# A change to a kernel

A Trainium2 kernel in raw Bass. Each change is traced through the code before it is run; then its result is given, and at the end why.

## The inputs

From the reference program:

~~~python
kernel_name = 'mk_lm_tower_d1_tok_ids768_r4_4f48ef'
~~~

The reference program's inputs, by name, type and shape:

~~~text
x: int32 [8, 512]
fside_BS_values: float32 [8, 512]
L0_tok_word_emb: float32 [25426, 192]
L0_tok_tok_type_emb: float32 [2, 192]
L0_tok_pos_emb: float32 [512, 192]
L0_tok_promoter_k: float32 [25426, 64]
L0_tok_promoter_W: float32 [64, 192]
L0_tok_promoter_b: float32 [192]
L0_tok_co_exp_k: float32 [25426, 64]
L0_tok_co_exp_W: float32 [64, 192]
L0_tok_co_exp_b: float32 [192]
L0_tok_gene_family_k: float32 [25426, 64]
L0_tok_gene_family_W: float32 [64, 192]
L0_tok_gene_family_b: float32 [192]
L0_tok_peca_grn_k: float32 [25426, 64]
L0_tok_peca_grn_W: float32 [64, 192]
L0_tok_peca_grn_b: float32 [192]
L0_tok_cat_fc_W: float32 [961, 192]
L0_tok_cat_fc_b: float32 [192]
L0_tok_cat_ln_g: float32 [192]
L0_tok_cat_ln_b: float32 [192]
L0_tok_cat_proj_W: float32 [192, 192]
L0_tok_cat_proj_b: float32 [192]
L0_tok_ln_g: float32 [192]
L0_tok_ln_b: float32 [192]
L0_tok_homologous_index: int32 [25426]
L0_attn_qkv_weight: float32 [576, 192]
L0_attn_qkv_bias: float32 [576]
L0_attn_proj_weight: float32 [192, 192]
L0_attn_proj_bias: float32 [192]
L0_ffn_ln_gamma: float32 [192]
L0_ffn_ln_beta: float32 [192]
L0_ffn_router_w: float32 [192, 8]
L0_ffn_w1: float32 [8, 192, 768]
L0_ffn_w2: float32 [8, 768, 192]
~~~

## The kernel

This version passes the check below. Parts that the changes do not touch are left out, as marked.

~~~python
from contextlib import ExitStack
import concourse.bass as bass
from concourse import mybir
F32 = mybir.dt.float32
BF16 = mybir.dt.bfloat16
I32 = mybir.dt.int32
ALU = mybir.AluOpType
ACT = mybir.ActivationFunctionType
AX = mybir.AxisListType
ds = bass.ds
P = 128
NB, S = 8, 512
TPB = S // P
NT = NB * TPB
H = 192
# ... lines 16 to 20 left out
E, FF = 8, 768
# ... lines 22 to 35 left out
C_ID, C_TRI, C_ONE, C_LOW, C_CAP, C_F, C_I, C_PAD, C_TOK = 0, 128, 256, 384, 448, 456, 528, 600, 601
C_PADTOK = C_TOK + NT
C_END = C_PADTOK + 1
def after(eng, sem, n):
    if not isinstance(n, int) or n > 0:
        eng.wait_ge(sem, n)
# ... lines 42 to 50 left out
def build_program(nc, a, out_ext):
    ctx = ExitStack()
    with ctx:
# ... lines 54 to 60 left out
        const = sb("const", [P, C_END])
        ident = const[:, C_ID:C_ID + P]
        identb = sb("identb", [P, P], BF16)
        eps = sb("eps", [P, 2])
        lnp = sb("lnp", [P, 6, H])
# ... lines 66 to 76 left out
        def part(n):
            nonlocal at
            at += n
            return big[:, at - n:at]
        KS = part(2 * NH * S // 2).bitcast(BF16).rearrange("p (b h s) -> p b h s", b=2, h=NH)
        QS = part(2 * NH * S // 2).bitcast(BF16).rearrange("p (b h s) -> p b h s", b=2, h=NH)
        PT = part(2 * HG * S).rearrange("p (b h s) -> p b h s", b=2, h=HG)
        VV = part(2 * TPB * NH * 32).rearrange("p (b t h d) -> p b t h d", b=2, t=TPB, h=NH)
        xs = part(2 * 2 * S).rearrange("p (b k s) -> p b k s", b=2, k=2)
        at = NH * S
        G = part(4 * 512).rearrange("p (b n) -> p b n", b=4)
        GT = part(2 * 512).rearrange("p (b n) -> p b n", b=2)
        c1 = part(2 * H).rearrange("p (b n) -> p b n", b=2)
        u = part(2 * H).rearrange("p (b n) -> p b n", b=2)
        ex = part(2 * H).rearrange("p (b n) -> p b n", b=2)
        sg = part(2 * H).rearrange("p (b n) -> p b n", b=2)
        den = part(2 * H).rearrange("p (b n) -> p b n", b=2)
        q = part(2 * H).rearrange("p (b n) -> p b n", b=2)
        qT = part(2 * 2 * P).rearrange("p (b k n) -> p b k n", b=2, k=2)
        emb = part(2 * H).rearrange("p (b n) -> p b n", b=2)
        c2 = part(2 * H).rearrange("p (b n) -> p b n", b=2)
        xn = part(2 * H).rearrange("p (b n) -> p b n", b=2)
        wc = part(NTAB * 2 * H).rearrange("p (i k n) -> p i k n", i=NTAB, k=2)
        wkT = part(2 * NTAB * DK).rearrange("p (k i n) -> p k i n", k=2, i=NTAB)
        bk = part(2 * NTAB).rearrange("p (k i) -> p k i", k=2)
        fcb = part(H)
        ids = part(4).bitcast(I32)
        hid = part(4).bitcast(I32)
# ... lines 105 to 121 left out
        ps = ctx.enter_context(nc.psum_tensor("ps", [P, 8, 512], F32))
# ... lines 123 to 149 left out
        def a_sync(e):
            e.dma_start(const[:, :], a["const"]).then_inc(s_const, 16)
# ... lines 152 to 268 left out
        def a_act(e):
            e.preload_act_table_set("natural_log_exp_and_others")
            e.dma_start(lnp[:, :, :], a["lnp"]).then_inc(s_wvec, 16)
# ... lines 272 to 326 left out
        def a_dve(e):
            e.wait_ge(s_fused, 5)
            e.tensor_tensor(wfc[64:65, 3, :], ps[64:65, 4, 0:H], fcb[64:65, :], ALU.add).then_inc(s_wfc, 1)
# ... lines 330 to 332 left out
            def step(i, k):
                t1, t2, t3, t4, t5 = (tile_of(i, k, lag) for lag in (2, 3, 4, 5, 7))
                t6, t7, t8 = (tile_of(i, k, lag) for lag in (8, 9, 10))
                if t4:
# ... lines 337 to 339 left out
                    e.tensor_tensor(q[:, tk % 2, :], u[:, tk % 2, :], ex[:, tk % 2, :], ALU.mult).then_inc(q_ready, 1)
# ... lines 341 to 344 left out
                if t6:
# ... lines 346 to 348 left out
                    e.scalar_tensor_tensor(c2[:, p, :], emb[:, p, :], mv[:, 1, p, 0:1], lnp[:, 2, :],
                                           ALU.subtract, ALU.mult).then_inc(c2_done, 1)
                if t1:
                    mean_var(e, 0, t1[1] % 2, t1[2])
                if t6:
# ... lines 354 to 356 left out
                    e.scalar_tensor_tensor(hall[:, ds(s, 1), :].rearrange("p a n -> p (a n)"), c2[:, tk % 2, :],
                                           rstd[:, 1, tk % 2:tk % 2 + 1], lnp[:, 3, :], ALU.mult, ALU.add).then_inc(h_ready, 1)
                if t1:
# ... lines 360 to 362 left out
                    e.scalar_tensor_tensor(c1[:, p, :], ps[:, 2 + p, 0:H], mv[:, 0, p, 0:1], lnp[:, 0, :],
                                           ALU.subtract, ALU.mult).then_inc(c1_done, 1)
# ... lines 365 to 368 left out
                if t2:
# ... lines 370 to 374 left out
                    e.scalar_tensor_tensor(u[:, p, :], c1[:, p, :], rstd[:, 0, p:p + 1], lnp[:, 1, :],
                                           ALU.mult, ALU.add).then_inc(u_ready, 1)
                if t6:
                    mean_var(e, 2, t6[1] % 2, t6[2])
                if t5:
                    ti, tk, s = t5
                    e.wait_ge(pj_done, s + 1)
                    e.tensor_tensor(emb[:, tk % 2, :], ps[:, 5 + tk % 2, 0:H], pos[:, tk, :], ALU.add).then_inc(emb_ready, 1)
                if t3:
                    ti, tk, s = t3
                    e.wait_ge(e_ready, s + 1)
                    e.tensor_scalar(den[:, tk % 2, :], ex[:, tk % 2, :], 1e18, 1.0, ALU.min, ALU.add).then_inc(den_ready, 1)
# ... lines 387 to 390 left out
                if t7:
# ... lines 392 to 396 left out
                    e.tensor_scalar(xn[:, p, :], hall[:, ds(s, 1), :].rearrange("p a n -> p (a n)"), mv[:, 2, p, 0:1],
                                    rstd[:, 2, p:p + 1], ALU.subtract, ALU.mult).then_inc(x_ready, 1)
# ... lines 399 to 408 left out
        def smoothing(e):
# ... lines 410 to 413 left out
            e.tensor_scalar(lw, lw, -(1.0 - ALPHA), None, ALU.mult).then_inc(cs_dve, 1)
            e.wait_ge(cs_dve, 3)
            e.scalar_tensor_tensor(z, lg, ALPHA, lw, ALU.mult, ALU.add).then_inc(cs_dve, 1)
# ... lines 417 to 420 left out
            e.scalar_tensor_tensor(d2, p2, 2.0, v, ALU.mult, ALU.subtract).then_inc(cs_dve, 1)
            e.wait_ge(cs_dve, 7)
            e.tensor_tensor(up, d1, d2, ALU.is_gt).then_inc(cs_dve, 1)
            e.wait_ge(cs_dve, 8)
            e.scalar_tensor_tensor(cs, up, 1.0, p2, ALU.add, ALU.mult).then_inc(cs_dve, 1)
            e.wait_ge(cs_dve, 9)
            e.reciprocal(ics, cs).then_inc(cs_dve, 1)
            for kt in range(2):
                e.tensor_scalar(wqkv[0:HC, kt, :], wqkv[0:HC, kt, :], cs[:, kt:kt + 1], None, ALU.mult).then_inc(w_scaled, 1)
# ... lines 430 to 441 left out
        def room_part(n):
            nonlocal at
# ... lines 444 to 447 left out
        xf = room_part(2 * TPB * H).rearrange("p (b t n) -> p b t n", b=2, t=TPB)
# ... lines 449 to 451 left out
        def rpart(n):
            nonlocal at2
# ... lines 454 to 457 left out
        c5 = rpart(2 * H).rearrange("p (b n) -> p b n", b=2)
        entry = rpart(2 * TPB * 2 * 2).rearrange("p (b t a n) -> p b t a n", b=2, t=TPB, a=2)
        sel = rpart(2 * TPB * E).rearrange("p (b t n) -> p b t n", b=2, t=TPB)
        cum = rpart(2 * E).rearrange("p (b n) -> p b n", b=2)
        bsel = rpart(E)
        above = rpart(TPB * E * E)
        equal = rpart(TPB * E * E)
        probs, dif, rk, first, second, slot, tmp, tmp2 = (
# ... lines 466 to 476 left out
        R = 23
# ... lines 478 to 502 left out
        hs_ready, res_ready, res_out, xhat_ready = sem("hs_ready"), sem("residual_ready"), sem("residual_stored"), sem("xhat_ready")
        c5_done, xff_ready = sem("c5_done"), sem("xff_ready")
        xt4_done, xt4_ready, lg_done = sem("xff_turned"), sem("xff_turned_ready"), sem("logits_done")
        route, rexp, rank_done, slots_ready = sem("routing_steps"), sem("routing_exp_done"), sem("rank_done"), sem("slots_ready")
# ... lines 507 to 510 left out
        SB = 3
        S1, S2, PVB, MISC = 0, SB, 6, 7
# ... lines 513 to 521 left out
        p2_done, exp_done, pv_done, pvs_ready = sem("p2_done"), sem("exp_done"), sem("pv_done"), sem("pvs_ready")
        sum_log, rsum_ready = sem("sum_log_done"), sem("reciprocal_sums_ready")
        shf_done, ot_ready, h2_ready = sem("sums_spread"), sem("ot_ready"), sem("h2_ready")
        op_done = [sem(f"out_proj_done{k}") for k in range(2)]
        def batch_of(i, kb, lag):
            i, kb = i + (kb - lag) // 2, (kb - lag) % 2
            if isinstance(i, int) and not 0 <= 2 * i + kb < NB:
                return None
            return i, kb, 2 * i + kb
        def group_of(i, m, lag):
            i, m = i + (m - lag) // 6, (m - lag) % 6
            if isinstance(i, int) and not 0 <= 6 * i + m < NB * NG:
                return None
            return i, m, 6 * i + m
        def upto(n, most):
            return max(0, min(n, most)) if isinstance(n, int) else n
        def qk_job(e, i, kb, b, m, free):
            e.wait_ge(xs_ready, 2 * b + 2)
            free()
            e.matmul(ps[:, MISC, :], wqkv[0:HC, 0, P * m:P * m + P], xs[0:HC, kb, 0, :], start=True, stop=False)
            e.matmul(ps[:, MISC, :], wqkv[0:HC + 1, 1, P * m:P * m + P], xs[0:HC + 1, kb, 1, :],
                     start=False, stop=True).then_inc(qk_done, 1)
        def v_job(e, i, kb, b, jj, free):
            free()
            for t in range(2):
                sl = slice(P * (2 * jj + t), P * (2 * jj + t) + P)
                e.matmul(ps[:, MISC, H * t:H * t + H], xs[0:HC, kb, 0, sl], wqkv[0:HC, 0, 2 * H:3 * H], start=True, stop=False)
                m = e.matmul(ps[:, MISC, H * t:H * t + H], xs[0:HC + 1, kb, 1, sl], wqkv[0:HC + 1, 1, 2 * H:3 * H],
                             start=False, stop=True)
            m.then_inc(v_done, 1)
        def b_steps(e, step):
            pipeline(e, NB // 2, 2, 4, step, 2)
        def b_pe(e):
            e.wait_ge(w_scaled, 2)
            e.wait_ge(b_fill, 3)
            e.wait_ge(s_identb, 1)
            def p1(n, m, x):
                kb, g, h, qt = m // 3, m % 3, x // TPB, x % TPB
                after(e, max_done, NS * n + x + 1 - SB)
                e.matmul(ps[:, S1 + (NS * m + x) % SB, :], QS[0:QROWS, kb, HG * g + h, P * qt:P * qt + P],
                         KS[0:QROWS, kb, HG * g + h, :], start=True, stop=True).then_inc(p1_done, 1)
            def p2(n, m, x):
                kb, kt, h = m // 3, x // HG, HG * (m % 3) + x % HG
                after(e, exp_done, NS * n + x + 1 - SB)
                e.matmul(ps[:, S2 + (NS * m + x) % SB, :], KS[0:QROWS + NEG, kb, h, P * kt:P * kt + P],
                         QS[0:QROWS + NEG, kb, h, :], start=True, stop=True).then_inc(p2_done, 1)
            def pv(n, m, kt):
                kb, g = m // 3, m % 3
                e.wait_ge(exp_done, NS * n + HG * kt + HG)
                if kt == 0:
                    after(e, pvs_ready, n)
                for h in range(HG):
                    mm = e.matmul(ps[32 * h:32 * h + 32, PVB, :], VV[:, kb, kt, HG * g + h, :], PT[:, kt % 2, h, :],
                                  start=kt == 0, stop=kt == TPB - 1)
                mm.then_inc(pv_done, 1)
            def turn(rt, hf):
                _, p, b = rt
                e.wait_ge(xff_ready, 2 * b + hf + 1)
                for t in range(2):
                    for kt in range(2):
                        m = e.transpose(ps[0:HC, MISC, P * (2 * t + kt):P * (2 * t + kt) + P],
                                        xf[:, p, 2 * hf + t, HC * kt:HC * kt + HC], ident)
                m.then_inc(xt4_done, 1)
            def logits(rt):
                e.wait_ge(xt4_ready, 2 * rt[2] + 2)
                for t in range(TPB):
                    for kt in range(2):
                        m = e.matmul(ps[:, MISC, E * t:E * t + E], xfT[0:HC, t, kt, :], wr[:, kt, :], start=kt == 0, stop=kt == 1)
                m.then_inc(lg_done, 1)
            def ranks(rt):
                _, p, b = rt
                one = const[:, C_ONE:C_ONE + P]
                e.wait_ge(route, R * b + R_SEL)
                e.matmul(ps[:, MISC, 0:TPB * E], const[:, C_TRI:C_TRI + P],
                         sel[:, p, :, :].rearrange("p t n -> p (t n)"), start=True, stop=False)
# ... lines 597 to 605 stand in the diff
                rt = batch_of(i, kb, 4)
                had = lambda lag: upto(b + 1 - lag, NB)
                pending = [(qk_copied, 6 * had(0)), (v_ready, 2 * had(0)), (nmt_ready, upto(3 * b - 1, NB * NG)),
                           (h2_ready, 2 * had(2))]
                if isinstance(i, int):
                    pending += [(xt4_ready, 2 * had(4)), (route, R * (had(4) - 1) + R_SLOT)]
                else:
                    pending = [(h2_ready, 2 * had(2))]
                def free():
                    for which, n in pending:
                        after(e, which, n)
                def job(which, n):
                    pending[:] = [(which, n)]
                for g in range(3):
                    cur, neg, old, last = (group_of(i, 3 * kb + g, lag) for lag in (3, 4, 5, 6))
                    if att and g == 0:
                        e.wait_ge(stack_in[att[1]], 192 * (att[0] + 1))
                    if att and g == 2:
                        e.wait_ge(v_ready, 2 * att[2] + 2)
                    if old:
                        e.wait_ge(neg_in[old[1] % 2], 32 * (3 * old[0] + old[1] // 2 + 1))
                    for k in range(8):
                        if cur:
                            p1(cur[2], cur[1], 2 * k)
                        if old:
                            p2(old[2], old[1], 2 * k)
                        if cur:
                            p1(cur[2], cur[1], 2 * k + 1)
                        if old:
                            p2(old[2], old[1], 2 * k + 1)
                        if k == 1 and last:
                            pv(last[2], last[1], 3)
                        if k in (3, 5, 7) and old:
                            pv(old[2], old[1], k // 2 - 1)
                        if k == 2 and neg:
                            ng, nm = neg[2], neg[1]
                            e.wait_ge(np_ready, ng + 1)
                            free()
                            for t in range(TPB):
                                mm = e.transpose(ps[0:2 * HG, MISC, 0:S // 2].bitcast(BF16)[:, P * t:P * t + P],
                                                 npt[:, nm % 2, t, :], identb[:, :])
                            mm.then_inc(nt_done, 1)
                            job(nmt_ready, ng + 1)
                        if rt and g == 0 and k in (1, 3):
                            free()
                            turn(rt, k // 2)
                            job(xt4_ready, 2 * rt[2] + k // 2 + 1)
                        if nxt:
                            if g == 0 and k in (4, 5, 6):
                                qk_job(e, *nxt, k - 4, free)
                                job(qk_copied, 6 * nxt[2] + 2 * (k - 3))
                            if g == 2 and k in (3, 4):
                                v_job(e, *nxt, k - 3, free)
                                job(v_ready, 2 * nxt[2] + k - 2)
                        if rt and g == 0 and k == 7:
                            free()
                            logits(rt)
                            job(route, R * rt[2] + R_DIF)
                        if rt and g == 2 and k == 0:
                            free()
                            ranks(rt)
                            job(route, R * rt[2] + R_SLOT)
                        if prv and g == 2 and k in (5, 7):
                            jj = (k - 5) // 2
                            pi, pk, pb = prv
                            e.wait_ge(ot_ready, 3 * pb + 3)
                            free()
                            for t in range(2):
                                sl = slice(P * (2 * jj + t), P * (2 * jj + t) + P)
                                for gg in range(NG):
                                    mm = e.matmul(ps[:, MISC, H * t:H * t + H], OT[:, pk, gg, sl], wo[:, gg, :],
                                                  start=gg == 0, stop=gg == NG - 1)
                            mm.then_inc(op_done[pk], 1)
                            job(h2_ready, 2 * pb + jj + 1)
            b_steps(e, step)
            e.wait_ge(route, R * NB)
            e.matmul(ps[:, PVB, 0:E], const[:, C_ONE:C_ONE + P], cum[:, NB % 2, :], start=True, stop=True).then_inc(cnt_done, 1)
        def qk_evac(e, m, i, kb):
# ... lines 684 to 687 left out
            e.activation(qk32[:, p, :], ps[:, MISC, :], ACT.Copy).then_inc(qk_copied, 1)
# ... lines 689 to 693 left out
            e.activation(parts[:, p, 0, :], ps[:, MISC, :], ACT.Copy).then_inc(qk_copied, 1)
        def v_evac(e, jj, kb, x, used):
            e.wait_ge(v_done, x + 1)
            after(e, pv_done, used)
            e.activation(VV[:, kb, 2 * jj:2 * jj + 2, :, 0:HD],
                         ps[:, MISC, 0:2 * H].rearrange("p (t h d) -> p t h d", t=2, h=NH), ACT.Copy).then_inc(v_ready, 1)
        def b_act(e):
# ... lines 701 to 706 left out
            def route_act(g, k, i, kb, nm, rt):
                if rt and g == 0 and k in (1, 3):
                    hf = k // 2
                    e.wait_ge(xt4_done, 2 * rt[2] + hf + 1)
                    after(e, lg_done, rt[2])
                    e.activation(xfT[0:HC, 2 * hf:2 * hf + 2, :, :],
                                 ps[0:HC, MISC, :].rearrange("p (t k n) -> p t k n", t=2, k=2), ACT.Copy).then_inc(xt4_ready, 1)
                if nm and g == 0 and k == 7:
                    norm(0, nm[2])
                if rt and g == 1 and k == 1:
                    e.wait_ge(route, R * rt[2] + R_DIF)
                    e.activation(probs[:, :, :], dif[:, :, :], ACT.Exp).then_inc(rexp, 1)
                if nm and g == 1 and k in (4, 5):
                    b = nm[2]
                    e.wait_ge(aff_ready[0], 2 * b + 2)
                    after(e, xhat_ready, TPB * b)
# ... lines 723 to 730 left out
                    for t in range(2 * (k - 6), 2 * (k - 6) + 2):
                        x = hall[:, ds(TPB * b + t, 1), :].rearrange("p a n -> p (a n)")
                        e.activation(x, x, ACT.Identity, bias=nmr[:, 0, t:t + 1], scale=rp1[:, t:t + 1]).then_inc(res_ready, 1)
                if nm and g == 2 and k == 1:
                    norm(1, nm[2])
                if nm and g == 2 and k in (6, 7):
                    ni, p, b = nm
                    e.wait_ge(aff_ready[1], b + 1)
                    after(e, x_out[p], 16 * ni)
                    after(e, xt4_done, 2 * (b - 1))
                    for t in range(2 * (k - 6), 2 * (k - 6) + 2):
                        e.activation(xf[:, p, t, :], hs[:, t, :], ACT.Identity, bias=nmr[:, 1, t:t + 1],
                                     scale=rs4[:, 1, t:t + 1]).then_inc(xhat_ready, 1)
            def step(i, kb):
                nxt, nm, rt = batch_of(i, kb, 0), batch_of(i, kb, 3), batch_of(i, kb, 4)
                for g in range(3):
                    neg, old, last = (group_of(i, 3 * kb + g, lag) for lag in (4, 5, 6))
                    for k in range(8):
                        if old:
                            n, m = old[2], old[1]
                            for x in (2 * k, 2 * k + 1):
                                kt, h = x // HG, x % HG
                                e.wait_ge(p2_done, NS * n + x + 1)
                                if h == 0:
                                    after(e, pv_done, 4 * n + kt - 1)
                                e.activation(PT[:, kt % 2, h, :], ps[:, S2 + (NS * m + x) % SB, :],
                                             ACT.Exp, scale=SCALE).then_inc(exp_done, 1)
                        if k == 1 and last:
                            e.wait_ge(pv_done, 4 * last[2] + 4)
                            after(e, ot_ready, last[2])
                            e.activation(pvs[:, :], ps[:, PVB, :], ACT.Copy).then_inc(pvs_ready, 1)
                        if k == 2 and neg:
                            e.wait_ge(nt_done, neg[2] + 1)
                            after(e, neg_in[neg[1] % 2], 32 * (3 * neg[0] + neg[1] // 2))
                            e.activation(nmT[:, neg[1] % 2, :], ps[0:2 * HG, MISC, 0:S // 2].bitcast(BF16),
                                         ACT.Copy).then_inc(nmt_ready, 1)
                        if k == 3 and last:
                            if isinstance(i, int) and last[2] == 0:
                                e.wait_ge(c_pad, 64)
                            e.wait_ge(shf_done, last[2] + 1)
                            e.activation(sums[:, :], sums[:, :], ACT.Ln).then_inc(sum_log, 1)
                            e.wait_ge(sum_log, last[2] + 1)
                            e.activation(rsum[:, :], sums[:, :], ACT.Exp, scale=-1.0).then_inc(rsum_ready, 1)
                        if k == 3 and neg:
                            e.wait_ge(nmt_ready, neg[2] + 1)
                            nk, ng = neg[1] // 3, neg[1] % 3
                            for pt in range(NEG):
                                e.dma_start(QS[QROWS + pt:QROWS + pt + 1, nk, HG * ng:HG * ng + HG, :],
                                            nmT[HG * pt:HG * pt + HG, neg[1] % 2, :]).then_inc(neg_in[neg[1] % 2], 16)
                        if nxt:
                            if g == 0 and k in (4, 5, 6):
                                qk_evac(e, k - 4, nxt[0], nxt[1])
                            if g == 2 and k in (3, 4):
                                v_evac(e, k - 3, nxt[1], 2 * nxt[2] + k - 3, 4 * NG * (nxt[2] - 1))
                        route_act(g, k, i, kb, nm, rt)
            b_steps(e, step)
        def split(e, i, kb, m):
            x = 6 * i + 3 * kb + m
            p = (3 * kb + m) % 2
            e.wait_ge(qk_copied, 2 * x + 2)
            after(e, parts_ready, x)
            e.tensor_tensor(rest[:, :], qk32[:, p, :], parts[:, p, 0, :], ALU.subtract).then_inc(rest_done, 1)
            e.wait_ge(rest_done, x + 1)
            gate(e)
            e.tensor_copy(parts[:, p, 1, :], rest[:, :]).then_inc(mid_done, 1)
            e.wait_ge(mid_done, x + 1)
            e.tensor_tensor(parts[:, p, 2, :], rest[:, :], parts[:, p, 1, :], ALU.subtract).then_inc(parts_ready, 1)
        def b_pool(e):
            e.memset(VV[:, :, :, :, HD:32], 1.0).then_inc(b_fill, 1)
            e.wait_ge(b_fill, 1)
            e.memset(KS[QROWS:QROWS + NEG, :, :, :], 1.0).then_inc(b_fill, 1)
            e.wait_ge(b_fill, 2)
            e.memset(xs[HC:HC + 1, :, 1, :], 1.0).then_inc(b_fill, 1)
            e.wait_ge(b_fill, 3)
            e.memset(zero, 0.0).then_inc(c_zero, 1)
            e.wait_ge(c_zero, 1)
# ... lines 807 to 818 stand in the diff
                        e.wait_ge(c_pad, 64)
                    for t in range(TPB):
                        for x in range(2):
                            e.indirect_dma_start(out=lists, out_offset=bass.IndirectOffsetOnAxis(ap=slots[:, rt[1], t, x:x + 1], axis=0),
                                                 in_=entry[:, rt[1], t, x, :], in_offset=None).then_inc(scat[rt[1]], 16)
            b_steps(e, step)
        def b_sync(e):
            def stacks(i, kb):
                if not isinstance(i, int) or i > 0:
                    after(e, stack_in[kb], 192 * i)
                    gate(e)
                for m in range(3):
                    x = 6 * i + 3 * kb + m
                    e.wait_ge(parts_ready, x + 1)
                    gate(e)
                    e.dma_start(qkd[kb, m], parts[:, (3 * kb + m) % 2, :, :]).then_inc(stored[m], 16)
                for m in range(3):
                    e.wait_ge(stored[m], 16 * (2 * i + kb + 1))
                    gate(e)
                after(e, p2_done, NS * NG * (2 * i + kb - 1))
                gate(e)
                rows = qkd[kb].rearrange("m p j s -> (m p) j s")
                for which, dst, prt in ((0, QS, QPARTS), (1, KS, KPARTS)):
                    src = rows[H * which:H * which + H].rearrange("(h d) j s -> d h j s", h=NH)
                    for j in range(QP):
                        e.dma_start(dst[HD * j:HD * j + HD, kb, :, :], src[:, :, prt[j], :]).then_inc(stack_in[kb], 16)
            e.wait_ge(c_zero, 3)
            e.dma_start(lists[0:E * CAP, :].rearrange("(p n) c -> p (n c)", p=P), zero).then_inc(c_pad, 16)
            e.dma_start(lists[E * CAP:E * CAP + P, :], pad_entry).then_inc(c_pad, 16)
            e.dma_start(xrows[NB * S:NB * S + P, :], zero[:, 0:H]).then_inc(c_pad, 16)
            e.dma_start(out_ext[NB * S:NB * S + P, :], zero[:, 0:H]).then_inc(c_pad, 16)
            def step(i, kb):
                nxt, nm, rt = batch_of(i, kb, 0), batch_of(i, kb, 3), batch_of(i, kb, 4)
                if rt:
                    b = rt[2]
                    e.wait_ge(xff_ready, 2 * b + 2)
                    e.dma_start(xrows[ds(S * b, S), :].rearrange("(t p) c -> p t c", p=P), xf[:, rt[1], :, :]).then_inc(x_out[rt[1]], 16)
                if nxt:
                    stacks(nxt[0], nxt[1])
                if nm:
                    b = nm[2]
                    e.wait_ge(res_ready, TPB * b + TPB)
                    e.dma_start(out_ext[ds(S * b, S), :].rearrange("(t p) c -> p t c", p=P),
                                hall[:, ds(TPB * b, TPB), :]).then_inc(res_out, 16)
            b_steps(e, step)
        def b_dve(e):
            e.wait_ge(b_fill, 3)
            e.memset(cum[:, 0, :], 0.0).then_inc(c_fill, 1)
            e.wait_ge(c_fill, 1)
            def spread(x):
                return x.unsqueeze(2).broadcast_to((P, TPB, E))
            def sums4(n, b, hf):
                for t in (2 * hf, 2 * hf + 1):
                    if n == 0:
                        gate(e)
                        e.bn_stats(st4[:, 0, t, :], hall[:, ds(TPB * b + t, 1), :].rearrange("p a n -> p (a n)")).then_inc(bn4[0], 1)
                    else:
                        e.wait_ge(hs_ready, TPB * b + TPB)
                        gate(e)
                        e.bn_stats(st4[:, 1, t, :], hs[:, t, :]).then_inc(bn4[1], 1)
            def mean_var4(n, b):
                e.wait_ge(bn4[n], TPB * b + TPB)
                after(e, rs4_ready[n], b)
                gate(e)
                for t in range(TPB):
                    e.bn_aggr(mv4[:, n, t, :], st4[:, n, t, :]).then_inc(mv4_ready[n], 1)
            def offsets(n, b):
                e.wait_ge(mv4_ready[n], TPB * b + TPB)
                e.wait_ge(rs4_ready[n], b + 1)
                after(e, (res_ready, xhat_ready)[n], TPB * b)
# ... lines 889 to 902 stand in the diff
                    nonlocal n
                    n += 1
                    ins.then_inc(route, 1)
                def have(k):
                    e.wait_ge(route, R * b + k)
                if part == 0:
                    lg = ps[:, MISC, 0:TPB * E].rearrange("p (t n) -> p t n", t=TPB)
                    e.wait_ge(lg_done, b + 1)
                    did(e.tensor_reduce(mx, lg, AX.X, ALU.max))
                    have(1)
                    did(e.tensor_tensor(dif, lg, spread(mx), ALU.subtract))
                    return
                if part == 1:
                    e.wait_ge(rexp, b + 1)
                    did(e.tensor_reduce(sm, probs, AX.X, ALU.add))
                    have(3)
                    did(e.reciprocal(rs, sm))
                    have(4)
# ... lines 921 to 940 stand in the diff
                did(e.tensor_scalar(sel[:, p, :, :], rk, 2.0, None, ALU.is_lt))
                did(e.tensor_scalar(first, rk, 0.0, None, ALU.is_equal))
                have(11)
                did(e.tensor_reduce(bsel, sel[:, p, :, :].rearrange("p t n -> p n t"), AX.X, ALU.add))
                did(e.tensor_scalar(second, rk, 1.0, None, ALU.is_equal))
                have(13)
                after(e, rank_done, b)
                did(e.tensor_tensor(cum[:, (p + 1) % 2, :], cum[:, p, :], bsel, ALU.add))
                assert n == 15
            def place(part, i, p, b):
                n = 15 if part == 0 else R
                def did(ins):
                    nonlocal n
                    n += 1
                    ins.then_inc(route, 1)
                def have(k):
                    e.wait_ge(route, R * b + k)
                if part == 0:
                    have(15)
                    did(e.tensor_tensor(tmp, first, probs, ALU.mult))
                    e.wait_ge(rank_done, b + 1)
                    did(e.tensor_tensor(slot, ps[:, MISC, 0:TPB * E].rearrange("p (t n) -> p t n", t=TPB),
                                        const[:, C_CAP:C_CAP + E].unsqueeze(1).broadcast_to((P, TPB, E)), ALU.add))
                    did(e.tensor_tensor(tmp2, second, probs, ALU.mult))
                    have(16)
                    did(e.tensor_reduce(pa, tmp, AX.X, ALU.add))
                    have(18)
                    did(e.tensor_reduce(pb_, tmp2, AX.X, ALU.add))
                    did(e.tensor_tensor(first, first, slot, ALU.mult))
                    have(20)
                    did(e.tensor_tensor(dn, pa, pb_, ALU.add))
                    did(e.tensor_tensor(second, second, slot, ALU.mult))
                    assert n == R
                    return
                have(22)
                e.reciprocal(rd, dn).then_inc(slot_sum, 1)
                e.tensor_reduce(sa, first, AX.X, ALU.add).then_inc(slot_sum, 1)
                have(R)
                e.tensor_reduce(sb_, second, AX.X, ALU.add).then_inc(slot_sum, 1)
                e.wait_ge(slot_sum, 3 * b + 3)
                after(e, scat[p], 128 * i)
                for x, pr_ in enumerate((pa, pb_)):
                    e.tensor_tensor(entry[:, p, :, x, 0], pr_, rd, ALU.mult).then_inc(gates_in, 1)
                    e.tensor_copy(entry[:, p, :, x, 1], const[:, ds(C_TOK + TPB * b, TPB)]).then_inc(gates_in, 1)
                e.tensor_copy(slots[:, p, :, 0], sa).then_inc(gates_in, 1)
                e.wait_ge(gates_in, 5 * b + 5)
# ... lines 987 to 995 stand in the diff
                if nm:
                    b = nm[2]
                    if g == 0 and k in (3, 5):
                        e.wait_ge(h2_ready, 2 * b + k // 4 + 1)
                        sums4(0, b, k // 4)
                    if g == 0 and k == 6:
                        mean_var4(0, b)
                    if g == 1 and k == 1:
                        offsets(0, b)
                    if g == 1 and k in (6, 7):
                        sums4(1, b, k - 6)
                    if g == 2 and k == 0:
                        mean_var4(1, b)
                    if g == 2 and k == 5:
                        offsets(1, b)
            def x_in(i, kb, b, kt):
                if kt == 0:
                    after(e, qk_done, 3 * (b - 1))
                    after(e, v_done, 2 * (b - 1))
                e.tensor_scalar(xs[0:HC, kb, kt, :], xT[0:HC, ds(b, 1), kt, :].rearrange("p a n -> p (a n)"),
                                ics[:, kt:kt + 1], None, ALU.mult).then_inc(xs_ready, 1)
            def step(i, kb):
                nxt, prv, nm, rt = (batch_of(i, kb, lag) for lag in (0, 2, 3, 4))
                if isinstance(i, int) and i == 0 and kb == 0:
                    x_in(*nxt, 0)
                    x_in(*nxt, 1)
                    for m in range(3):
                        split(e, 0, 0, m)
                    nxt = None
                for g in range(3):
                    cur, neg, last = (group_of(i, 3 * kb + g, lag) for lag in (3, 4, 6))
                    for k in range(8):
                        if cur:
                            n, m = cur[2], cur[1]
                            if k == 0:
                                after(e, nt_done, n - 1)
                            for uu in range(2):
                                x = NS * n + 2 * k + uu
                                e.wait_ge(p1_done, x + 1)
                                e.tensor_reduce(nmx[:, m % 2, 2 * (k % 2) + uu, k // 2:k // 2 + 1], ps[:, S1 + (NS * m + 2 * k + uu) % SB, :],
                                                AX.X, ALU.max, negate=True).then_inc(max_done, 1)
                        if k == 0 and neg:
                            n, m = neg[2], neg[1]
                            e.wait_ge(max_done, NS * n + NS)
                            e.tensor_copy(npt[:, m % 2, :, 0:HG], nmx[:, m % 2, :, :]).then_inc(nh_done, 1)
                            e.wait_ge(nh_done, n + 1)
                            e.tensor_tensor(npt[:, m % 2, :, HG:2 * HG], nmx[:, m % 2, :, :], npt[:, m % 2, :, 0:HG],
                                            ALU.subtract).then_inc(np_ready, 1)
                        route_dve(g, k, nm, rt)
                        if nxt and g == 0 and k in (1, 2):
                            x_in(*nxt, k - 1)
                        if k == 2 and last:
                            n = last[2]
                            e.wait_ge(pvs_ready, n + 1)
                            gate(e)
                            e.stream_shuffle(sums[:, :], pvs[:, :], [HD] * 32).then_inc(shf_done, 1)
                        if k == 4 and last:
                            n, m = last[2], last[1]
                            lk, lg = m // 3, m % 3
                            e.wait_ge(rsum_ready, n + 1)
                            after(e, op_done[lk], 2 * last[0])
                            e.tensor_tensor(OT[:, lk, lg, :], pvs[:, :], rsum[:, :], ALU.mult).then_inc(ot_ready, 1)
                        if prv and g == 2 and k in (6, 7):
                            jj = k - 6
                            e.wait_ge(op_done[prv[1]], 2 * prv[0] + jj + 1)
                            hh = hall[:, ds(4 * prv[2] + 2 * jj, 2), :].rearrange("p a n -> p (a n)")
                            e.tensor_tensor(hh, ps[:, MISC, 0:2 * H], hh, ALU.add).then_inc(h2_ready, 1)
            b_steps(e, step)
        def c_begin(e):
            e.wait_ge(h2_ready, 2 * NB)
        def c_sync(e):
            c_begin(e)
            for x in range(E):
                e.dma_start(w1[0:HC, x, :, :], a["w1"][:, x, :, :]).then_inc(s_w, 16)
                e.dma_start(w2[:, x, :, :], a["w2"][:, x, :, :]).then_inc(s_w, 16)
        def make_plan(e):
            n = 0
            def did(ins):
                nonlocal n
                n += 1
                ins.then_inc(plan, 1)
                e.wait_ge(plan, n)
# ... lines 1078 to 1080 left out
            did(e.tensor_scalar(nti, nti, P - 1, None, ALU.add))
            did(e.tensor_scalar(nti, nti, P.bit_length() - 1, None, ALU.arith_shift_right))
            did(e.tensor_copy(ntl, nti))
            did(e.tensor_scalar(ntl, ntl, float(P), None, ALU.mult))
            pair = above[:, 0:E * E].rearrange("p (e f) -> p e f", e=E)
            did(e.tensor_tensor(pair, ntl.unsqueeze(1).broadcast_to((P, E, E)),
                                const[:, C_LOW:C_LOW + E * E].rearrange("p (e f) -> p e f", e=E), ALU.mult))
            did(e.tensor_reduce(start, pair, AX.X, ALU.add))
            did(e.tensor_tensor(stop_, start, cnt, ALU.add))
            did(e.tensor_tensor(shift, const[:, C_CAP:C_CAP + E], start, ALU.subtract))
            did(e.tensor_scalar(shift, shift, const[:, C_PAD:C_PAD + 1], None, ALU.subtract))
            f, tile_row = const[:, C_F:C_F + DT], const[:, C_I:C_I + DT]
            did(e.tensor_scalar(idx, f, 0.0, const[:, C_PAD:C_PAD + 1], ALU.mult, ALU.add))
            did(e.tensor_scalar(tef, tile_row, start[:, 1:2], None, ALU.is_ge))
            for x in range(E):
                did(e.tensor_scalar(lt_, f, stop_[:, x:x + 1], None, ALU.is_lt))
                did(e.scalar_tensor_tensor(in_, f, start[:, x:x + 1], lt_, ALU.is_ge, ALU.mult))
                did(e.scalar_tensor_tensor(lt_, f, shift[:, x:x + 1], in_, ALU.add, ALU.mult))
                did(e.tensor_tensor(idx, idx, lt_, ALU.add))
                if x >= 2:
                    did(e.scalar_tensor_tensor(tef, tile_row, start[:, x:x + 1], tef, ALU.is_ge, ALU.add))
# ... lines 1102 to 1120 left out
        def d_pe(e):
            e.wait_ge(s_w, 2 * E * 16)
            e.wait_ge(plan_ready, 1)
            def step(i, k):
                if t := dtile(i, k, 3):
# ... lines 1126 to 1129 left out
                    for hf in range(2):
                        after(e, silu_done, 2 * (s - 2) + hf + 1)
                        for c in range(3):
                            f0 = FH * hf + P * c
                            for kt in range(2):
                                m = e.matmul(ps[:, 1 + 2 * (tk % 2) + hf, P * c:P * c + P], w1s[0:HC, tk % 2, kt, f0:f0 + P],
# ... lines 1136 to 1155 left out
        def d_act(e):
            def step(i, k):
                if t := dtile(i, k, 3):
                    ti, tk, s = t
                    for hf in range(2):
                        e.wait_ge(hd_done, 2 * s + hf + 1)
                        after(e, y_done, s - 1)
                        e.activation(hT[:, tk % 2, 3 * hf:3 * hf + 3, :],
                                     ps[:, 1 + 2 * (tk % 2) + hf, 0:FH].rearrange("p (c n) -> p c n", c=3), ACT.Silu).then_inc(silu_done, 1)
                        if hf == 0 and (t2 := dtile(i, k, 2)):
# ... lines 1166 to 1181 left out
        def d_dve(e):
# ... lines 1183 to 1186 left out
            def step(i, k):
# ... lines 1188 to 1199 left out
                if t := dtile(i, k, 4):
# ... lines 1201 to 1203 left out
                    e.tensor_scalar(Y[:, tk % 2, :], ps[:, 6 + tk % 2, 0:H], eg[:, tk, 0:1], None, ALU.mult).then_inc(y_ready, 1)
            pipeline(e, DT // DU, DU, 4, step)
        def d_pool(e):
# ... lines 1207 to 1212 left out
            def step(i, k):
# ... lines 1214 to 1229 left out
                if t := dtile(i, k, 5):
# ... lines 1231 to 1235 left out
                    e.indirect_dma_start(out=out_ext, out_offset=bass.IndirectOffsetOnAxis(ap=toki[:, tk:tk + 1], axis=0),
                                         in_=Y[:, tk % 2, :], in_offset=None, compute_op=ALU.add).then_inc(added, 16)
# ... lines 1238 to 1266 left out
def host_arrays(I):
# ... lines 1268 to 1286 left out
    r["lnp"] = c(np.broadcast_to(vec[None], (P, 6, H)))
# ... lines 1288 to 1301 left out
    k[:, C_LOW:C_LOW + E * E] = np.tril(np.ones((E, E)), -1).reshape(1, -1)
# ... lines 1303 to 1308 left out
    r["const"] = k
# ... lines 1310 to 1321 left out
~~~

## The check

Each version is built for the chip and then run in the instruction-level simulator with its race detector on. The run must end, and the outputs must be finite and agree with the reference within bounds. A version can fail by a data race, a semaphore race, a deadlock, NaN or inf, wrong values, a read of memory that it has not written, or a refusal by the build. The simulator fills memory that was never written with NaN and refuses most reads of bytes that still belong to an earlier tile.

## Change 1, to the kernel above

~~~diff
--- before.py
+++ after.py
@@ -597,9 +597,8 @@
                 for t in range(1, TPB):
                     e.matmul(ps[:, MISC, E * t:TPB * E], one,
                              sel[:, p, 0:TPB - t, :].rearrange("p t n -> p (t n)"), start=False, stop=False)
-                for t in range(TPB):
-                    m = e.matmul(ps[:, MISC, E * t:E * t + E], one, cum[:, p, :], start=False, stop=t == TPB - 1)
-                m.then_inc(rank_done, 1)
+                e.matmul(ps[:, MISC, 0:TPB * E], one, cum[:, p, :].unsqueeze(1).broadcast_to((P, TPB, E)),
+                         start=False, stop=True).then_inc(rank_done, 1)
             def step(i, kb):
                 b = 2 * i + kb - 1
                 nxt, att, prv = (batch_of(i, kb, lag) for lag in range(3))
@@ -807,12 +806,45 @@
             e.memset(pad_entry[:, 0:1], 0.0).then_inc(c_zero, 1)
             e.wait_ge(c_zero, 2)
             e.tensor_copy(pad_entry[:, 1:2], const[:, C_PADTOK:C_PADTOK + 1]).then_inc(c_zero, 1)
+            def gamma_beta(p, b, hf):
+                x = xf[:, p, 2 * hf:2 * hf + 2, :]
+                c = c5[:, :, :]
+                e.wait_ge(xhat_ready, TPB * b + 2 * hf + 2)
+                after(e, xff_ready, 2 * b + hf)
+                e.tensor_tensor(c, x, lnp[:, 4, :].unsqueeze(1).broadcast_to((P, 2, H)), ALU.mult).then_inc(c5_done, 1)
+                e.wait_ge(c5_done, 2 * b + hf + 1)
+                e.tensor_tensor(x, c, lnp[:, 5, :].unsqueeze(1).broadcast_to((P, 2, H)), ALU.add).then_inc(xff_ready, 1)
+            def compare(p, b):
+                n = 5
+                def did(ins):
+                    nonlocal n
+                    n += 1
+                    ins.then_inc(route, 1)
+                def have(k):
+                    e.wait_ge(route, R * b + k)
+                ab = above.rearrange("p (t e f) -> p t e f", t=TPB, e=E)
+                have(5)
+                q4 = probs.unsqueeze(2).broadcast_to((P, TPB, E, E))
+                p4 = probs.unsqueeze(3).broadcast_to((P, TPB, E, E))
+                eq = equal.rearrange("p (t e f) -> p t e f", t=TPB, e=E)
+                low = const[:, C_LOW:C_LOW + E * E].unsqueeze(1).broadcast_to((P, TPB, E * E))
+                did(e.tensor_tensor(eq, q4, p4, ALU.is_equal))
+                did(e.tensor_tensor(ab, q4, p4, ALU.is_gt))
+                have(6)
+                eqt = equal.rearrange("p (t e) -> p t e", t=TPB)
+                did(e.tensor_tensor(eqt, eqt, low, ALU.mult))
+                have(8)
+                did(e.tensor_tensor(above, above, equal, ALU.add))
             def step(i, kb):
                 nxt, rt = batch_of(i, kb, 0), batch_of(i, kb, 4)
+                if rt:
+                    gamma_beta(rt[1], rt[2], 0)
+                    gamma_beta(rt[1], rt[2], 1)
                 if nxt and not (isinstance(i, int) and nxt[2] == 0):
                     for m in range(3):
                         split(e, nxt[0], nxt[1], m)
                 if rt:
+                    compare(rt[1], rt[2])
                     e.wait_ge(slots_ready, rt[2] + 1)
                     gate(e)
                     if isinstance(i, int) and rt[2] == 0:
@@ -889,14 +921,6 @@
                 if n == 0:
                     e.tensor_scalar(rp1, rs4[:, 0, :], 1.0, None, ALU.add).then_inc(aff_ready[0], 1)
                 e.scalar_tensor_tensor(nmr[:, n, :], mv4[:, n, :, 0], -1.0, rs4[:, n, :], ALU.mult, ALU.mult).then_inc(aff_ready[n], 1)
-            def gamma_beta(p, b, hf):
-                x = xf[:, p, 2 * hf:2 * hf + 2, :]
-                c = c5[:, :, :]
-                e.wait_ge(xhat_ready, TPB * b + 2 * hf + 2)
-                after(e, xff_ready, 2 * b + hf)
-                e.tensor_tensor(c, x, lnp[:, 4, :].unsqueeze(1).broadcast_to((P, 2, H)), ALU.mult).then_inc(c5_done, 1)
-                e.wait_ge(c5_done, 2 * b + hf + 1)
-                e.tensor_tensor(x, c, lnp[:, 5, :].unsqueeze(1).broadcast_to((P, 2, H)), ALU.add).then_inc(xff_ready, 1)
             def choose(part, i, p, b):
                 n = (0, 2, 5, 9)[part]
                 def did(ins):
@@ -921,20 +945,6 @@
                     did(e.tensor_tensor(probs, probs, spread(rs), ALU.mult))
                     return
                 ab = above.rearrange("p (t e f) -> p t e f", t=TPB, e=E)
-                if part == 2:
-                    have(5)
-                    q4 = probs.unsqueeze(2).broadcast_to((P, TPB, E, E))
-                    p4 = probs.unsqueeze(3).broadcast_to((P, TPB, E, E))
-                    eq = equal.rearrange("p (t e f) -> p t e f", t=TPB, e=E)
-                    low = const[:, C_LOW:C_LOW + E * E].unsqueeze(1).broadcast_to((P, TPB, E * E))
-                    did(e.tensor_tensor(eq, q4, p4, ALU.is_equal))
-                    did(e.tensor_tensor(ab, q4, p4, ALU.is_gt))
-                    have(6)
-                    eqt = equal.rearrange("p (t e) -> p t e", t=TPB)
-                    did(e.tensor_tensor(eqt, eqt, low, ALU.mult))
-                    have(8)
-                    did(e.tensor_tensor(above, above, equal, ALU.add))
-                    return
                 have(9)
                 did(e.tensor_reduce(rk, ab, AX.X, ALU.add))
                 have(10)
@@ -987,9 +997,7 @@
                 e.tensor_copy(slots[:, p, :, 1], sb_).then_inc(slots_ready, 1)
             def route_dve(g, k, nm, rt):
                 if rt:
-                    if g == 0 and k in (0, 1):
-                        gamma_beta(rt[1], rt[2], k)
-                    if (g, k) in ((1, 0), (1, 1), (1, 3), (1, 5)):
+                    if (g, k) in ((1, 0), (1, 1), (1, 5)):
                         choose((k + 1) // 2, *rt)
                     if g == 2 and k in (1, 3):
                         place(k // 2, *rt)
~~~

### Trace

1. Hunks in the diff's order.
 - `ranks`: four matmuls of `one` by `cum[:, p, :]`, each into 8 columns of bank `MISC`, become one matmul into 32 columns. The moving operand is `cum` broadcast to (128, 4, 8). `rank_done` moves onto it.
 - `b_pool`: gains `gamma_beta` (xf, c5, lnp; `c5_done`, `xff_ready`) and `compare` (probs, equal, above, const; `route` counts 6 to 9). The step order is now gamma_beta twice, splits, compare, `slots_ready` wait, scatter.
 - `b_dve`: loses `gamma_beta`, loses part 2 of `choose`, and loses the calls at g=0, k=0,1 and at (1, 3).

2. Values of the `ranks` matmul. Before, block t of columns 8t..8t+7 received one.T @ cum. Now column 8t+e reads moving element (t, e), which is cum[e] through a zero step, so every block receives the same sum. The first matmul has `start=True` over all 32 columns, and this one has `start=False`, so it accumulates where the bits are set. The output is 128 bytes, inside one bank.

3. Is the moving operand legal? Partitions come from dim 0 with 128 rows, and the later dims step 0 and 1 inside the row. Output and moving operand both have 32 free elements, although one is 2-D and the other 3-D. The printed matmuls always flatten the moving side, so whether the builder compares shapes or only counts is not visible. The Trainium skill states no rule against it. This remains a small build risk.

4. Does one increment cover the group? DVE waits `e.wait_ge(rank_done, b + 1)`. The Trainium skill's TensorE page says matmuls complete in program order, so the last matmul's increment covers those before it. The write of `cum[:, (p+1)%2]` waits `rank_done` at b, so the matmul reading that slot for batch b-1 has finished.

5. `route` numbering. For batch b, part 0 gives counts 1 and 2, and part 1 gives 3, 4 and 5. Pool waits `have(5)`, and `did` counts eq=6, ab=7, eqt=8, sum=9. DVE's next call is at (1, 5): (5+1)//2 = 3, n = 9, opening with `have(9)`. For b=0 the values are 5 then 9; for b=3, 74 then 78; for b=7, 166 then 170. `assert n == 15` still holds: six `did` calls follow n=9.

6. Can two engines' increments meet one wait? Between 23b+5 and 23b+9 DVE issues no `route` increment, because parts 0 and 1 are finished and part 3 stands behind `have(9)`. Pool issues none outside 6 to 9 and starts behind `have(5)`. Count 5 itself needs all of DVE's five increments, and the fifth is the final write of probs. The hand-over is strict in both directions.

7. Inside `compare`, eq and ab are issued with no wait between, and `have(6)` follows. Could ab's increment meet it first? The Trainium skill's GPSIMD page says an instruction completes when all eight cores are done, and each core starts N+1 only after its share of N. So ab cannot complete before eq. Then `have(6)` means eq landed, and eqt may rewrite `equal`. `have(8)` needs eq, ab and eqt. The sum is the only candidate for 9. All of this stays within a partition, so the page's warning about a different core's partitions does not bite.

8. Buffers of `compare` across batches. DVE reads `above` through `ab` in the `rk` reduction (count 10). Pool's next write of `above` waits 23(b+1)+5, which cannot come before count 10 of b. ACT's next Exp into probs waits `R * rt[2] + R_DIF` of the following batch, later than Pool's reads. `make_plan` reuses `above` on DVE after part 3 of b=7, which has waited for 9.

9. `gamma_beta` on Pool. It waits `xhat_ready` at 4b+2 and 4b+4, from ACT's writes of xf in the previous step. c5 is protected by `after(e, xff_ready, 2 * b + hf)`, and the add by `c5_done` at 2b+hf+1. For b=0, hf=1: xff 1, then c5 2. For b=7: xff 14 and 15. Readers of xf (PE `turn`, Sync's `xrows` DMA) still wait `xff_ready`. ACT's overwrite of that xf slot waits `x_out[p]`, whose DMA waited on xff. lnp was loaded in the first phase and read there by DVE, whose later work reaches Pool through `aff_ready` and `xhat_ready`.

10. Engine legality. All moved operands are SBUF: xf, c5, probs, equal, above, const, lnp. None is in PSUM, which GpSimd cannot reach. The widest is partition plus three free dims (4, 8, 8). Whether Pool takes `is_equal` and `is_gt` is not stated by the Trainium skill; `mult` and `add` are ordinary there. The names `route`, `above`, `equal`, `probs`, `lnp`, `R` all lie in the enclosing scope.

11. Deadlock question: PE at g=0, k=1 waits `xff_ready` 2b+1, now from Pool. Pool reaches it only after the previous step's `slots_ready` and scatter. That `slots_ready` comes from DVE `place` part 1 at g=2, k=3 of the previous step, which needs `ranks` at PE g=2, k=0 of the previous step. Everything points backwards.

12. Next cycle candidate: DVE at (1, 5) waits Pool's count 9, and Pool does the three splits first. Splits need `qk_copied`, from ACT at g=0, k=4 to 6, fed by PE `qk_job` in the same places. Those need `free()` on `xt4_ready`, hence `turn`, hence gamma_beta, which Pool issues before the splits. The third m reuses the first's `parts` slot; Sync stores it after `parts_ready`, and Sync's own first wait, `xff_ready` 2b+2, is also satisfied before the splits. No split needs DVE work at g=1, k=5.

13. Then `have(5)` in `compare`: it needs logits at PE g=0, k=7, part 0 at DVE (1, 0), Exp at ACT g=1, k=1 and part 1 at DVE (1, 1). All precede DVE's (1, 5). PE's `ranks` waits `R_SEL` from part 3, at g=2. The chain closes forwards. In the drain steps nxt is None, and Pool does gamma_beta, compare and scatter in the same order. In the first step rt is None, so neither new helper runs.

14. Lines 42 to 50, `gate` and the waits of lines 689 to 693 are left out, so they are not settled. `rest_done`, `mid_done` and `parts_ready` are already shared by DVE (batch 0) and Pool, so a semaphore handed between these two engines is not new in kind.

15. Weighing. No race, stall or wrong count follows from the printed lines. The riskiest new access is DVE's read of `above` written by Pool, closed by `have(9)` against Pool's fourth `did`. What remains is build risk: the 3-D moving operand and the comparisons on Pool. The forecast is a pass.

Verdict before the run: it passes the check (chance of passing: 75 in 100).

### Result

The version was refused by the build.

~~~text
AssertionError: tensor_tensor on nc.gpsimd: is_equal with in0 dt.float32, in1 dt.float32 and out dt.float32 has no Pool-engine datapath: with a floating-point out the Pool engine runs only pow, or add, subtract and mult on floating-point inputs (neuron-cc: NCC_IBIR766 "the Pool engine only supports pow/add/subtract/mult for float TensorTensor", or NCC_IXCG966 / NCC_IXCG083 when in0 is a 32- or 64-bit integer); use nc.vector.tensor_tensor
  line 553, in b_steps: pipeline(e, NB // 2, 2, 4, step, 2)
  line 48, in pipeline: step(i, k)
  line 847, in step: compare(rt[1], rt[2])
  line 831, in compare: did(e.tensor_tensor(eq, q4, p4, ALU.is_equal))
~~~

## Trying a fix

The build refuses `did(e.tensor_tensor(eq, q4, p4, ALU.is_equal))` in `compare`, which `b_pool` now runs: with a floating-point output, a Pool `tensor_tensor` offers only pow, add, subtract and mult. Steps 10 and 15 left this open. The next line, `did(e.tensor_tensor(ab, q4, p4, ALU.is_gt))`, has the same fault, which the message does not reach. The multiply by `low`, the add into `above` and both operations of `gamma_beta` are allowed. A repair can return the two comparisons to VectorE and leave the rest on Pool. DVE then makes `route` counts 6 and 7, Pool 8 and 9. Pool must wait for 7, not 6: after 6 alone `above` may be unwritten, and Pool's increment could pass for the one of `is_gt`.

~~~diff
--- before.py
+++ after.py
@@ -816,5 +816,5 @@
                 e.tensor_tensor(x, c, lnp[:, 5, :].unsqueeze(1).broadcast_to((P, 2, H)), ALU.add).then_inc(xff_ready, 1)
             def compare(p, b):
-                n = 5
+                n = 7
                 def did(ins):
                     nonlocal n
@@ -823,13 +823,6 @@
                 def have(k):
                     e.wait_ge(route, R * b + k)
-                ab = above.rearrange("p (t e f) -> p t e f", t=TPB, e=E)
-                have(5)
-                q4 = probs.unsqueeze(2).broadcast_to((P, TPB, E, E))
-                p4 = probs.unsqueeze(3).broadcast_to((P, TPB, E, E))
-                eq = equal.rearrange("p (t e f) -> p t e f", t=TPB, e=E)
                 low = const[:, C_LOW:C_LOW + E * E].unsqueeze(1).broadcast_to((P, TPB, E * E))
-                did(e.tensor_tensor(eq, q4, p4, ALU.is_equal))
-                did(e.tensor_tensor(ab, q4, p4, ALU.is_gt))
-                have(6)
+                have(7)
                 eqt = equal.rearrange("p (t e) -> p t e", t=TPB)
                 did(e.tensor_tensor(eqt, eqt, low, ALU.mult))
@@ -946,4 +939,12 @@
                     return
                 ab = above.rearrange("p (t e f) -> p t e f", t=TPB, e=E)
+                if part == 2:
+                    have(5)
+                    q4 = probs.unsqueeze(2).broadcast_to((P, TPB, E, E))
+                    p4 = probs.unsqueeze(3).broadcast_to((P, TPB, E, E))
+                    eq = equal.rearrange("p (t e f) -> p t e f", t=TPB, e=E)
+                    did(e.tensor_tensor(eq, q4, p4, ALU.is_equal))
+                    did(e.tensor_tensor(ab, q4, p4, ALU.is_gt))
+                    return
                 have(9)
                 did(e.tensor_reduce(rk, ab, AX.X, ALU.add))
@@ -998,5 +999,5 @@
             def route_dve(g, k, nm, rt):
                 if rt:
-                    if (g, k) in ((1, 0), (1, 1), (1, 5)):
+                    if (g, k) in ((1, 0), (1, 1), (1, 3), (1, 5)):
                         choose((k + 1) // 2, *rt)
                     if g == 2 and k in (1, 3):
~~~

Pool keeps only mult and add. `have(7)` on Pool and `have(9)` on DVE hand `equal`, `above` and `route` over strictly, and DVE's next write of `equal` follows its earlier `have(9)`. The comparisons at (1, 3) need no Pool work, so no cycle appears. The refusal may still hide others: the 3-D moving operand in `ranks`, a left-out limit on waits, or a race of `gamma_beta` on Pool. A pass is the likelier outcome. Chance of passing: 80 in 100.

The patched version passed the check.

The pass confirms that `mult`, `add` and the broadcast matmul in `ranks` build; the patched version was not run on a chip. The patch cures the fault and gives up only the move of the two comparisons. "Pool must wait for 7, not 6" is false: the multiply touches only `equal`, and `have(8)` already needs both comparisons and the multiply. Waiting for 7 orders the multiply behind `is_gt`, an overlap given up without need. "The comparisons at (1, 3) need no Pool work" is false too: their `have(5)` rests on the logits, and the logits on `xf`, which `gamma_beta` finishes on Pool. Pool issues that work before the splits and `compare`, and the comparisons need nothing from `compare` of their own batch, so there is still no cycle.

## Why change 1 failed

The rule comes from the build: with a floating-point out, Pool's `tensor_tensor` runs pow, or add, subtract and mult on floating-point inputs. A comparison is none of these. Before change 1 the same lines stood in `choose` under `b_dve`, on the Vector engine, so the rule did not apply to them.

On a chip. The build refuses this version, so no program exists and nothing reaches a chip.

The trace in hindsight. Step 10 held the deciding place: it named `is_equal` and `is_gt` on Pool as unsettled and moved on, and step 15 counted them only as build risk beside a forecast of a pass. An open question about an engine's operations was treated as near permission.

The printed kernel gave a hint, not a proof. The Pool `tensor_tensor` calls in `split` use `ALU.subtract`, while the comparisons on `rk` in `choose` stand on the Vector engine. The refusal itself rests on the build's rule.

The other build risk, step 3's broadcast moving operand, did not come true: the patched version keeps that matmul and passes. The count arithmetic of steps 5 and 6 was not run in the refused version. The patched version keeps the same numbers 6 to 9, split between the two engines.

To carry over. When a `tensor_tensor` moves from the Vector engine to Pool, check its ALU operation against its dtypes: with a floating-point out the build accepts pow, or add, subtract and mult on floating-point inputs, and refuses `is_equal`.
